# A change to a kernel

A Trainium2 kernel in raw Bass. Each change is traced through the code before it is run; then its result is given, and at the end why.

## The inputs

From the reference program:

~~~python
kernel_name = 'mk_adaln_d1_jaxref_r4_22f9aa'
~~~

The reference program's inputs, by name, type and shape:

~~~text
L0_attn_x: float32 [2, 1024, 512]
L0_attn_Wq: float32 [512, 512]
L0_attn_Wk: float32 [32, 512]
L0_attn_Wv: float32 [32, 512]
L0_attn_Wo: float32 [512, 512]
L0_attn_w_pre: float32 [512]
L0_attn_w_qn: float32 [32]
L0_attn_w_kn: float32 [32]
L0_ffn_router_weight: float32 [64, 512]
L0_ffn_e_bias: float32 [64]
L0_ffn_w_gate: float32 [64, 512, 176]
L0_ffn_w_up: float32 [64, 512, 176]
L0_ffn_w_down: float32 [64, 176, 512]
L0_ffn_sh_gate: float32 [512, 176]
L0_ffn_sh_up: float32 [512, 176]
L0_ffn_sh_down: float32 [176, 512]
L0_c: float32 [2, 512]
L0_wmod: float32 [512, 3072]
~~~

## The kernel

This version passes the check below. Parts that the changes do not touch are left out, as marked.

~~~python
import concourse.bass as bass
from concourse import mybir
from contextlib import ExitStack
B, S, D = 2, 1024, 512
H, HD = 16, 32
P = 128
NTOK = B * S
TPB = S // P
NT = NTOK // P
KC = D // P
GH = 4
NG = H // GH
E, EI, TOPK, GROUPS, TOPG = 64, 176, 8, 8, 4
CAP = 2 * 1024 * TOPK // E
HALVES = CAP // P
NSLOT = E * CAP
ROUTED_SCALE = 2.5
LN_EPS, RMS_EPS = 1e-5, 1e-6
EXTRA = CAP
IA = 112
IB = EI - IA
NSH = NTOK // CAP
TPF = 2
NF = NT // TPF
RING = 3
SERIAL = 4
ROUND = 6
ROUNDS = (E - 2) // ROUND
CW = 256
CT = CW // P
CPB = S // CW
NCHUNK = NTOK // CW
QK = 3 * HD + 2
RT = 4
XT = 4
NR = NT // RT
PROBS = 4
LAG = 2
LN_EXP_SET = 6
OFFSET = 6
FIRST, LAST = -3, NT + 4
C_ID = 0
C_COS = P
C_SIN = C_COS + TPB * HD
C_EROW = C_SIN + TPB * HD
C_TRI = C_EROW + E
C_TRASH = C_TRI + GROUPS * GROUPS
NCONST = C_TRASH + RT * TOPK
def build_program(nc, x, c_t, wmod, wq_t, wkv_t, wo_t, w_pre, w_qn, w_kn, router_t, e_bias,
                  gate_up, w_down, sh_gate_up, sh_down, consts, masks, tokids, slot_init, out):
    f32, f32r, bf16, i32 = mybir.dt.float32, mybir.dt.float32r, mybir.dt.bfloat16, mybir.dt.int32
    ALU, ACT, AX = mybir.AluOpType, mybir.ActivationFunctionType, mybir.AxisListType
    ds = bass.ds
    h2_dram = nc.dram_tensor("h2_dram", [NTOK + EXTRA, D + E], f32).ap()
    acc_dram = [nc.dram_tensor(f"acc_dram{p}", [NTOK + EXTRA, D], f32).ap() for p in range(2)]
    rows_dram = nc.dram_tensor("rows_dram", [B, 4 * D], f32).ap()
    slot_dram = nc.dram_tensor("slot_dram", [NSLOT + RT * TOPK * P, 1], i32).ap()
    ctx = ExitStack()
    with ctx:
        def sem(name):
            return ctx.enter_context(nc.semaphore(name))
        def sb(where, name, shape, dt=f32):
            return where.enter_context(nc.sbuf_tensor(name, shape, dt))
# ... lines 64 to 82 left out
        att = ExitStack()
# ... lines 84 to 100 left out
        mod_rows = sb(pre, "mod_rows", [B, 4, D])
        mask_s = sb(pre, "mask_s", [P, 2 * P])
        wqn_s = sb(pre, "wqn_s", [P, HD])
        wkn_s = sb(pre, "wkn_s", [P, HD])
# ... lines 105 to 111 left out
        RG = RT * GROUPS
# ... lines 113 to 131 left out
        sel_b = sb(att, "sel_b", [P, RT, E], bf16)
        selsum = sb(att, "selsum", [P, E])
        wts = sb(att, "wts", [P, RT, E])
        wsum = sb(att, "wsum", [P, RT])
        wrec = sb(att, "wrec", [P, RT])
        key8 = sb(att, "key8", [P, RT, TOPK])
        miss8 = sb(att, "miss8", [P, RT, TOPK])
        h2 = sb(att, "h2", [P, 2, D])
        h2T = sb(att, "h2T", [P, KC, P])
        sq = sb(att, "sq", [P, H + 1, HD])
        kT = sb(att, "kT", [P, B, S], f32r)
        v_sb = sb(att, "v_sb", [P, B, TPB, HD])
        sums_s = sb(att, "sums_s", [P, 2, CW])
        scratch = sb(att, "scratch", [P, D])
        st2 = sb(att, "st2", [P, 2, 6])
        mv2 = sb(att, "mv2", [P, 2, 2])
        ve2 = sb(att, "ve2", [P, 2])
        rstd2 = sb(att, "rstd2", [P, 2])
        oms = sb(att, "oms", [P, CT])
        orstd = sb(att, "orstd", [P, 2, CT])
        ssq = sb(att, "ssq", [P, H + 1])
        ms = sb(att, "ms", [P, H + 1])
        rr = sb(att, "rr", [P, H + 1])
        nmax = sb(att, "nmax", [P, 2, H])
        seen = sb(att, "seen", [P, E])
        seen_b = sb(att, "seen_b", [P, E], bf16)
        idx8 = sb(att, "idx8", [P, RT, TOPK], i32)
        pay = sb(att, "pay", [P, RT], i32)
        att.close()
        moe = ExitStack()
        fin_a = ExitStack()
        acc_a = sb(fin_a, "acc_a", [P, NF, TPF, D])
        fin_a.close()
        sh_gu = sb(moe, "sh_gu", [P, KC, 2 * EI])
        sh_d = sb(moe, "sh_d", [IA, 2, D])
        sh_gu_hi = sb(moe, "sh_gu_hi", [P, KC, 2 * EI], f32r)
        sh_gu_lo = sb(moe, "sh_gu_lo", [P, KC, 2 * EI], f32r)
        sh_d_hi = sb(moe, "sh_d_hi", [P, 2, D], f32r)
        sh_d_lo = sb(moe, "sh_d_lo", [IA, D], f32r)
        sh_end = sb(moe, "sh_end", [P, NF * TPF * D - 3 * KC * 2 * EI - 5 * D])
        fin_b = ExitStack()
        acc_b = sb(fin_b, "acc_b", [P, NF, TPF, D])
        fin_b.close()
        xg = [sb(moe, f"xg{r}", [P, HALVES, D + E]) for r in range(RING)]
        x_hi = [sb(moe, f"x_hi{p}", [P, KC, CAP], f32r) for p in range(2)]
        x_lo = [sb(moe, f"x_lo{p}", [P, KC, CAP], f32r) for p in range(2)]
        gact_a = [sb(moe, f"gact_a{p}", [IA, CAP]) for p in range(2)]
        gact_b = [sb(moe, f"gact_b{p}", [IB, CAP]) for p in range(2)]
        hid = sb(moe, "hid", [IA, 2, CAP])
# ... lines 181 to 193 left out
        ps = ctx.enter_context(nc.psum_tensor("ps", [P, 8, 512], f32))
        def pair(n):
            return ps[:, 2 * n:2 * n + 2, :]
        ga, sbias, cscale = (mods[:, n, :, :] for n in range(3))
        ident = con[:, C_ID:C_ID + P]
# ... lines 199 to 226 left out
        (s_var, s_rstd, s_xn, s_xT, s_hT, s_q, s_qk, s_square, s_rope, s_ms, s_rr, s_parts, s_pack, s_packT, s_mm,
         s_max, s_nmax, s_st, s_qT) = (sem("s_" + n) for n in (
             "var", "rstd", "xn", "xT", "hT", "q", "qk", "square", "rope", "ms", "rr", "parts", "pack", "packT", "mm",
             "max", "nmax", "st", "qT"))
        s_sc, s_exp, s_mask, s_pv, s_on, s_div = (sem("s_" + n) for n in ("sc", "exp", "mask", "pv", "on", "div"))
        s_rec, s_t2, s_hi2 = (sem("s_" + n) for n in ("rec", "t2", "hi2"))
# ... lines 233 to 245 left out
        def hold(eng, semaphore, value):
            eng.wait_ge(semaphore, value)
            eng.sem_inc(s_step, 1)
        def accumulator(e):
            return e % 2 if e < E - SERIAL else 1
        def adds_before(e, a):
            return sum(accumulator(k) == a for k in range(e))
        def xtile(t):
            return xres[:, t, :]
        def rows(b, tile):
            return tile[:, ds(b, 1), :].rearrange("p a n -> p (a n)")
        S_BANK, PV_BANK, Z_BANK, MAX_BANK, X_BANK, Y_BANK = 0, 2, 3, 4, 6, 7
        def heads_in(width):
            return min(GH, 512 // width)
        def pieces(i):
            width = (i + 1) * P
            if width <= 512:
                return H // heads_in(width)
            return H + H // heads_in(width - 512)
        def pieces_before(t):
            return sum(pieces(k % TPB) for k in range(t))
        def pieces_at(i, h):
            width = (i + 1) * P
            if width <= 512:
                k = heads_in(width)
                return [(h // k, h, k, 0, width)] if h % k == 0 else []
            k = heads_in(width - 512)
            found = [(h + h // k, h, 1, 0, 512)]
            if h % k == k - 1:
                found.append((h + h // k + 1, h + 1 - k, k, 512, width))
            return found
        def max_view(n, heads, width):
            bank = ps[:, MAX_BANK + n % 2, :].rearrange("p (a k) -> p a k", a=heads)
            return bank[:, :, 0:width]
        def keys(q):
            return CT * (q % CPB + 1)
        def steps_before(q):
            return sum(NG * keys(k) for k in range(q))
        def steps_at(m, lag=0):
            found = []
            for q in range(NCHUNK):
                start = (CT * q + CT) * H + OFFSET + lag
                for n in range(NG * keys(q)):
                    if start + n * CT * H // (NG * keys(q)) == m:
                        found.append((q, n // keys(q), n % keys(q)))
            return found
        def step_of(q, g, kt):
            return steps_before(q) + g * keys(q) + kt
        def masks_before(q, g, kt):
            return (q * NG + g) * CT + (kt - (keys(q) - CT))
        def first_query(q, kt):
            return max(0, kt - (keys(q) - CT)) * P
        def unit_bank(n):
            return ps[:, S_BANK + n % 2, :].rearrange("p (a k) -> p a k", a=2)
        SLOTTED = 16 * RT * TOPK
        ROUTE_AT = [(RT * r + 8) * H + 6 for r in range(NR)]
        FILL_AT = [(RT * r + 9) * H + 8 for r in range(NR)]
# ... lines 303 to 309 left out
            def load_x(c):
                sp.dma_start(xres[:, XT * c:XT * c + XT, :], xv[:, XT * c:XT * c + XT, :])\
                  .then_inc(s_x[c * XT // TPB], 16)
# ... lines 313 to 328 left out
            def store_weights(r):
                sp.wait_ge(s_wts, r + 1)
                sp.dma_start(h2_dram[r * RT * P:(r + 1) * RT * P, D:D + E].rearrange("(t p) e -> p t e", p=P),
                             wts[:, :, :]).then_inc(s_wts_out, 16)
# ... lines 333 to 348 left out
            def load_up(e, p):
                sp.dma_start(e_gu[p][:, :, :], gate_up[ds(e, 1), :, :, :].rearrange("a p c n -> p (a c) n"))\
                  .then_inc(s_wu[p], 16)
            def load_down(e, p):
                sp.dma_start(e_d[p][:, 0, :], w_down[ds(e, 1), 0:IA, :].rearrange("a i n -> (a i) n"))\
                  .then_inc(s_wd[p], 16)
                sp.dma_start(e_d[p][0:IB, 1, :], w_down[ds(e, 1), IA:EI, :].rearrange("a i n -> (a i) n"))\
                  .then_inc(s_wd[p], 16)
# ... lines 357 to 387 left out
        def _(pool):
            def inv_sqrt(dst, src, n):
                return pool.tensor_tensor(dst, src, mhalf[:, 0:n], ALU.pow)
            def fill_slots(r, k):
                if k == 0:
                    pool.wait_ge(s_pay, r + 1)
                ii, j = divmod(k, TOPK)
                pool.indirect_dma_start(
                    out=slot_dram, out_offset=bass.IndirectOffsetOnAxis(ap=idx8[:, ii, j:j + 1], axis=0),
                    in_=pay[:, ii:ii + 1], in_offset=None).then_inc(s_slot, 16)
            pool.memset(h2[:, :, :], 0.0).then_inc(s_zero, 1)
            for b in range(B):
# ... lines 400 to 405 left out
            def head_rms(t):
                pool.wait_ge(s_ms, t + 1)
                inv_sqrt(rr[:, :], ms[:, :], H + 1).then_inc(s_rr, 1)
            def tile_rstd(t):
                slot = t % 2
                pool.wait_ge(s_var2, t + 1)
                inv_sqrt(rstd2[:, slot:slot + 1], ve2[:, slot:slot + 1], 1).then_inc(s_rstd2, 1)
            def causal(q, g, kt):
                n = step_of(q, g, kt)
                pool.wait_ge(s_exp, 2 * n + 2)
                at = first_query(q, kt)
                tile = probs[:, n % PROBS, :, at:at + P]
                pool.affine_select(out=tile, in_=tile, compare_op=ALU.is_ge, fill=0.0, base=0,
                                   pattern=[[0, GH], [1, P]], channel_multiplier=-1).then_inc(s_mask, 1)
            def row_rms(q):
                pool.wait_ge(s_oms, q + 1)
                inv_sqrt(orstd[:, q % 2, :], oms[:, :], CT).then_inc(s_orstd, 1)
# ... lines 423 to 449 left out
            def gather(e):
                r = (e + NSH) % RING
                pool.wait_ge(s_xd, e + NSH - RING + 1)
                for h in range(HALVES):
                    at = e * HALVES + h
                    pool.indirect_dma_start(
                        out=xg[r][:, h, :], out_offset=None, in_=h2_dram,
                        in_offset=bass.IndirectOffsetOnAxis(ap=slots[:, at:at + 1], axis=0)).then_inc(s_eg[r], 16)
            def add_rows(e):
# ... lines 459 to 466 left out
                for h in range(HALVES):
                    at = e * HALVES + h
                    pool.indirect_dma_start(
                        out=acc_dram[a], out_offset=bass.IndirectOffsetOnAxis(ap=slots[:, at:at + 1], axis=0),
                        in_=y[e % 2][:, h, :], in_offset=None, compute_op=ALU.add).then_inc(s_added[a], 16)
            for e in range(RING + 1):
                gather(e)
# ... lines 474 to 478 left out
        def _(act):
            act.dma_start(con[:, :], consts).then_inc(s_small, 16)
            act.dma_start(mask_s[:, :], masks).then_inc(s_small, 16)
            act.dma_start(wpre[:, :], w_pre).then_inc(s_small, 16)
            act.dma_start(tokid[:, :], tokids).then_inc(s_small, 16)
# ... lines 484 to 492 left out
            def modulate(t):
                b = t // TPB
                act.wait_ge(s_xT, t + 1)
                if t:
                    act.wait_ge(s_q, t)
                for cc in range(KC):
                    last = act.activation(hT[:, cc, :], ps[:, X_BANK, cc * P:(cc + 1) * P], ACT.Identity,
                                          bias=mcol[:, 0, cc, b:b + 1], scale=mcol[:, 1, cc, b:b + 1])
                last.then_inc(s_hT, 1)
            def key_value_out(t):
                b, i = divmod(t, TPB)
                if t:
                    act.wait_ge(s_rope, t)
                act.wait_ge(s_kv, t + 1)
                act.activation(qk[:, H, :], ps[:, X_BANK, 0:HD], ACT.Copy)
                act.activation(v_sb[:, b, i, :], ps[:, X_BANK, HD:2 * HD], ACT.Copy).then_inc(s_kve, 1)
            def query_out(t):
                act.wait_ge(s_q, t + 1)
                act.activation(qk[:, 0:H, :], ps[:, Y_BANK, :].rearrange("p (h d) -> p h d", d=HD), ACT.Copy)\
                   .then_inc(s_qk, 1)
            def normalise(t):
                if t % TPB == 0:
                    act.wait_ge(s_rstd, t // TPB + 1)
                if t:
                    act.wait_ge(s_xT, t)
                act.activation(xn[:, :], xtile(t), ACT.Identity, bias=center[:, t:t + 1], scale=rstd[:, t:t + 1])\
                   .then_inc(s_xn, 1)
            def second_high(t):
                act.wait_ge(s_t2, t + 1)
                if t >= 2:
                    act.wait_ge(s_st, (t - 1) * NG)
                act.activation(qs[:, t % 2, :, HD:2 * HD].bitcast(f32r), t2[:, 0:H, :], ACT.Copy).then_inc(s_hi2, 1)
            def squares(t):
                act.wait_ge(s_kve, t + 1)
                act.wait_ge(s_qk, t + 1)
                act.activation(sq[:, :, :], qk[:, :, :], ACT.Square).then_inc(s_square, 1)
            def pack_out(t):
                b, i = divmod(t, TPB)
                act.wait_ge(s_pack, t + 1)
                if t >= 2:
                    act.wait_ge(s_mm, pieces_before(t - 1))
                act.activation(qpT[:, t % 2, :, :], ps[:, Y_BANK, :].rearrange("p (g t) -> p g t", t=P), ACT.Copy)
                act.activation(kT[0:QK, b, i * P:i * P + P], ps[0:QK, X_BANK, 0:P], ACT.Copy)
            def keys_out(t):
                i = t % TPB
                if t and i == 0:
                    act.wait_ge(s_mm, pieces_before(t))
                for j in range(GH):
                    r = slice(HD * j, HD * j + HD)
                    last = act.activation(kpad[r, j, i * P:i * P + P], ps[0:HD, X_BANK, 0:P], ACT.Copy)
                last.then_inc(s_packT, 1)
            def stack_out(t, q4):
                q = t // CT
                if q4 == 0 and t == CT:
                    act.wait_ge(s_rows_out, 16)
                if q4 == 0 and q >= 2:
                    act.wait_ge(s_sc, 2 * steps_before(q - 1))
                act.wait_ge(s_st, t * NG + q4 + 1)
                at = t % CT * P
                act.activation(qT[q % 2][0:QK, GH * q4:GH * q4 + GH, at:at + P],
                               ps[0:QK, X_BANK + q4 % 2, :].rearrange("p (g t) -> p g t", t=P), ACT.Copy).then_inc(s_qT, 1)
            def exponentials(q, g, kt):
                n, off = step_of(q, g, kt), first_query(q, kt)
                if n == 0:
                    act.wait_ge(s_rows_out, 16)
                if n >= PROBS:
                    act.wait_ge(s_pv, (n - PROBS) // 2 + 1)
                for pr in range(2):
                    act.wait_ge(s_sc, 2 * n + pr + 1)
                    act.activation(probs[:, n % PROBS, 2 * pr:2 * pr + 2, off:CW], unit_bank(2 * n + pr)[:, :, off:CW],
                                   ACT.Exp).then_inc(s_exp, 1)
            def copy_out(q, g):
                act.wait_ge(s_pv, step_of(q, g, keys(q) - 1) // 2 + 1)
                if q >= 2:
                    act.wait_ge(s_at, CT * (q - 1))
                if q * NG + g >= 2:
                    act.wait_ge(s_div, q * NG + g - 1)
                total = sums_s[:, g % 2, :]
                act.activation(total, ps[:, PV_BANK, CW:2 * CW], ACT.Ln)
                act.activation(oT[:, q % 2, g, :], ps[:, PV_BANK, 0:CW], ACT.Copy).then_inc(s_on, 1)
                act.wait_ge(s_on, q * NG + g + 1)
                act.activation(total, total, ACT.Exp, scale=-1.0).then_inc(s_rec, 1)
            def rows_T(t):
                if t:
                    act.wait_ge(s_lg, t)
                act.wait_ge(s_h2t, t + 1)
                act.activation(h2T[:, :, :], ps[:, Z_BANK, :].rearrange("p (c t) -> p c t", t=P), ACT.Copy)\
                   .then_inc(s_h2T, 1)
            def logits_out(t):
                if t >= RT:
                    act.wait_ge(s_exr, t // RT)
                act.wait_ge(s_lg, t + 1)
                act.activation(ex[:, t % RT, :], ps[:, Z_BANK, 0:E], ACT.Exp, scale=-1.0).then_inc(s_ex, 1)
# ... lines 586 to 626 left out
            def rows_hi(n, p):
                hold(act, s_gu, n + 1)
                act.wait_ge(s_T, n + 3)
                act.activation(x_hi[p][:, :, :].rearrange(flat), pair(0).rearrange(flat), ACT.Copy).then_inc(s_xa, 1)
            def gates(n, p):
                hold(act, s_hidden, n + 1)
                act.wait_ge(s_gu, n + 3)
                act.activation(gact_a[p][:, :], ps[0:IA, 2 + p, 0:CAP], ACT.Silu)
                act.activation(gact_b[p][:, :], ps[0:IB, 4 + p, 0:CAP], ACT.Silu).then_inc(s_act, 1)
            def hidden_hi(n, p):
                hold(act, s_dn, n + 1)
                act.wait_ge(s_hidden, n + 3)
                act.activation(hid_hi[p][0:IA, 0, :], hid[:, 0, :], ACT.Copy)
                for r in range(2):
                    last = act.activation(hid_hi[p][r * IB:(r + 1) * IB, 1, :], hid[0:IB, 1, :], ACT.Copy)
                last.then_inc(s_hh, 1)
            def split_down(hi, whole):
                act.activation(hi[0:IA, 0, :], whole[:, 0, :], ACT.Copy)
                return act.activation(hi[0:IB, 1, :], whole[0:IB, 1, :], ACT.Copy)
            def up_hi(e, p, loads):
                hold(act, s_gu, e + (NSH + 1))
                hold(act, s_wu[p], loads * 16)
                act.activation(e_gu_hi[p][:, :, :].rearrange(flat), e_gu[p][:, :, :].rearrange(flat), ACT.Copy)\
                   .then_inc(s_guh, 1)
            def down_hi(e, p, loads):
                hold(act, s_dn, e + (NSH + 1))
                hold(act, s_wd[p], loads * 32)
                split_down(e_d_hi[p], e_d[p]).then_inc(s_dh, 1)
# ... lines 655 to 661 left out
            def step(n, p):
                gates(n + 1, 1 - p)
                rows_hi(n + 2, p)
                hidden_hi(n + 1, 1 - p)
# ... lines 666 to 673 left out
            def weighted(e, p):
                hold(act, s_yfree, e + 1)
                hold(act, s_dn, e + NSH + 3)
                act.activation(y[p][:, 0, :], ps[:, 6, :], ACT.Copy,
                               scale=weight[:, ds(e * HALVES, 1)]).then_inc(s_ya, 1)
# ... lines 679 to 695 left out
        def _(pe):
# ... lines 697 to 707 left out
            def turn_x(t):
                pe.wait_ge(s_xn, t + 1)
                if t:
                    pe.wait_ge(s_kve, t)
                for cc in range(KC):
                    last = pe.transpose(ps[:, X_BANK, cc * P:(cc + 1) * P], xn[:, cc * P:(cc + 1) * P], ident)
                last.then_inc(s_xT, 1)
            def project_kv(t, cc):
                if cc == 0:
                    pe.wait_ge(s_hT, t + 1)
                    if t >= 2:
                        pe.wait_ge(s_packT, t - 1)
                    if t >= 3:
                        pe.wait_ge(s_qT, (t - 3) * NG + 3)
                last = pe.matmul(ps[:, X_BANK, 0:2 * HD], hT[:, cc, :], wkv[:, cc, :], start=(cc == 0),
                                 stop=(cc == KC - 1))
                if cc == KC - 1:
                    last.then_inc(s_kv, 1)
            def project_q(t, cc):
                if cc == 0 and t >= 3:
                    pe.wait_ge(s_qT, (t - 2) * NG)
                last = pe.matmul(ps[:, Y_BANK, :], hT[:, cc, :], wq[:, cc, :], start=(cc == 0), stop=(cc == KC - 1))
                if cc == KC - 1:
                    last.then_inc(s_q, 1)
            def pack(t):
                pe.wait_ge(s_parts, t + 1)
                pe.wait_ge(s_hT, min(t + 3, NT))
                pe.wait_ge(s_kve, min(t + 2, NT))
                pe.wait_ge(s_qk, min(t + 2, NT))
                if t >= 2:
                    pe.wait_ge(s_qT, (t - 1) * NG)
                pe.transpose(ps[0:QK, X_BANK, 0:P], ks[:, :], ident)
                for g in range(NG):
                    last = pe.transpose(ps[:, Y_BANK, g * P:(g + 1) * P],
                                        t2[:, GH * g:GH * g + GH, :].rearrange("p j d -> p (j d)"), ident)
                last.then_inc(s_pack, 1)
            def row_max(t, h):
                i = t % TPB
                for n, first, heads, lo, hi in pieces_at(i, h):
                    if n == 0:
                        pe.wait_ge(s_packT, t + 1)
                    n += pieces_before(t)
                    if n >= 2:
                        pe.wait_ge(s_max, n - 1)
                    view, diagonal = max_view(n, heads, hi - lo), hi == (i + 1) * P
                    for a in range(heads):
                        last = pe.matmul(view[:, a, :], qpT[:, t % 2, (first + a) // GH, :],
                                         kpad[:, (first + a) % GH, lo:hi], start=(a == 0),
                                         stop=(a == heads - 1 and not diagonal))
                    if diagonal:
                        last = pe.matmul(view[:, :, hi - lo - P:hi - lo], ident_b[:, :],
                                         bias_b[:, :].unsqueeze(1).to_broadcast([P, heads, P]), start=False, stop=True)
                    last.then_inc(s_mm, 1)
            def stack(t, q4):
                if q4 == 0:
                    pe.wait_ge(s_nmax, t + 1)
                    pe.wait_ge(s_hi2, t + 1)
                    pe.wait_ge(s_packT, min(t + 2, NT))
                if q4 >= 2:
                    pe.wait_ge(s_qT, t * NG + q4 - 1)
                for j in range(GH):
                    last = pe.transpose(ps[0:QK, X_BANK + q4 % 2, j * P:(j + 1) * P], qs[:, t % 2, GH * q4 + j, :], ident)
                last.then_inc(s_st, 1)
            def scores(q, g, kt):
                b, off, n = q // CPB, first_query(q, kt), step_of(q, g, kt)
                if g == 0 and kt == 0:
                    pe.wait_ge(s_qT, CT * (q + 1) * NG)
                for pr in range(2):
                    if 2 * n + pr >= 2:
                        pe.wait_ge(s_exp, 2 * n + pr - 1)
                    head = GH * g + 2 * pr
                    pe.matmul(unit_bank(2 * n + pr)[:, :, off:CW], kT[0:QK, b, kt * P:kt * P + P],
                              qT[q % 2][0:QK, head:head + 2, off:CW], start=True, stop=True).then_inc(s_sc, 1)
            def values(q, g, k):
                b, n, last_pair = q // CPB, step_of(q, g, 2 * k), keys(q) // 2 - 1
                if k == 0 and q * NG + g:
                    pe.wait_ge(s_on, q * NG + g)
                if k == last_pair:
                    pe.wait_ge(s_mask, masks_before(q, g, 2 * k + 1) + 1)
                else:
                    pe.wait_ge(s_exp, 2 * n + 4)
                for at in (0, CW):
                    for kt in (2 * k, 2 * k + 1):
                        off = first_query(q, kt)
                        for j in range(GH):
                            last = pe.matmul(ps[HD * j:HD * j + HD, PV_BANK, at + off:at + CW],
                                             v_sb[:, b, kt, :] if at == 0 else ones[:, :],
                                             probs[:, (n + kt % 2) % PROBS, j, off:CW], start=(kt == 0 and at == 0),
                                             stop=(kt == keys(q) - 1 and at == CW))
                last.then_inc(s_pv, 1)
            def gram(q):
                pe.wait_ge(s_div, (q + 1) * NG)
                if q:
                    pe.wait_ge(s_ex, CT * q)
                for j in range(CT):
                    for g in range(NG):
                        rows_q = oT[:, q % 2, g, j * P:(j + 1) * P]
                        last = pe.matmul(ps[:, Z_BANK, j * P:(j + 1) * P], rows_q, rows_q, start=(g == 0),
                                         stop=(g == NG - 1))
                last.then_inc(s_oss, 1)
            def out_project(t, half):
                q, j = divmod(t, CT)
                if half == 0 and j == 0:
                    pe.wait_ge(s_oms, q + 1)
                if half == 0 and j:
                    pe.wait_ge(s_ex, t)
                for g in (2 * half, 2 * half + 1):
                    last = pe.matmul(ps[:, Z_BANK, :], oT[:, q % 2, g, j * P:(j + 1) * P], wo[:, g, :], start=(g == 0),
                                     stop=(g == NG - 1))
                if half:
                    last.then_inc(s_at, 1)
            def turn(t):
                pe.wait_ge(s_h2, t + 1)
                if t and t % RT == 0:
                    pe.wait_ge(s_posr, t // RT)
                for cc in range(KC):
                    last = pe.transpose(ps[:, Z_BANK, cc * P:(cc + 1) * P], h2[:, t % 2, cc * P:(cc + 1) * P], ident)
                last.then_inc(s_h2t, 1)
            def logits(t):
                pe.wait_ge(s_h2T, t + 1)
                for cc in range(KC):
                    last = pe.matmul(ps[:, Z_BANK, 0:E], h2T[:, cc, :], rw[:, cc, :], start=(cc == 0), stop=(cc == KC - 1))
                last.then_inc(s_lg, 1)
            def count(r):
                pe.wait_ge(s_sel, r + 1)
                if r < NR - 1:
                    pe.wait_ge(s_atd, RT * (r + 1) + 1)
                else:
                    pe.wait_ge(s_ex, NT)
                for i in range(RT):
                    dst = ps[:, Z_BANK, i * E:(i + 1) * E]
                    pe.matmul(dst, ones_b[:, :], seen_b[:, :], start=True, stop=False)
                    for before in range(i):
                        pe.matmul(dst, ones_b[:, :], sel_b[:, before, :], start=False, stop=False)
                    last = pe.matmul(dst, upper_b[:, :], sel_b[:, i, :], start=False, stop=True)
                last.then_inc(s_pos, 1)
            def modulation_row(n, k):
                if k == 0:
                    pe.wait_ge(s_rows_in[n // 2], 16)
                last = pe.matmul(ps[0:B, n, :], silu_c[:, k, :], wmod_b[:, k, n * D:(n + 1) * D], start=(k == 0),
                                 stop=(k == KC - 1))
                if k == KC - 1:
                    last.then_inc(s_mod, 1)
# ... lines 851 to 897 left out
            def turn_rows(n, r, arrived, loads):
                pe.wait_ge(s_xa, n)
                pe.wait_ge(s_xd, n)
                pe.wait_ge(arrived[r], loads * 32)
                for cc in range(KC):
                    for h in range(HALVES):
                        col = (cc % 2) * CAP + h * P
                        last = pe.transpose(ps[:, cc // 2, col:col + P], xg[r][:, h, cc * P:(cc + 1) * P], ident)
                last.then_inc(s_T, 1)
            def up(n, p, w_hi, w_lo):
# ... lines 908 to 913 left out
                def products(to, k):
                    dst, col, wide = to
                    w, rows_t = parts[k]
                    for cc in range(KC):
                        last = pe.matmul(dst, w[:, cc, col:col + wide], rows_t[:, cc, :],
                                         start=(k == 0 and cc == 0), stop=(k == 2 and cc == KC - 1))
                    return last
                for to in (both, gate):
                    for k in range(2):
# ... lines 923 to 929 left out
            def down(n, p, w_hi, w_lo):
                pe.wait_ge(s_hid, n + 1)
                pe.wait_ge(s_ya, n)
                pe.wait_ge(s_yd, n)
                products = ((hid_hi[p][0:IA, 0, :], w_hi[0:IA, 0, :]), (hid_hi[p][:, 1, :], w_hi[:, 1, :]),
                            (hid_hi[p][0:IA, 0, :], w_lo[:, :]), (hid_lo[p][0:IA, 0, :], w_hi[0:IA, 0, :]),
                            (hid_lo[p][:, 1, :], w_hi[:, 1, :]))
                for h in range(HALVES):
                    for k, (left, w) in enumerate(products):
                        last = pe.matmul(ps[:, 6 + h, :], left[:, h * P:(h + 1) * P], w, start=(k == 0),
                                         stop=(k == len(products) - 1))
                last.then_inc(s_dn, 1)
            def turn_shared(n):
                turn_rows(n, n % RING, s_xg, n // RING + 1)
# ... lines 944 to 951 left out
            def expert_up(e, p):
                pe.wait_ge(s_gul, e + 1)
                up(e + NSH, p, e_gu_hi[p], e_gu_lo[p])
            def expert_down(e, p):
                pe.wait_ge(s_dl, e + 1)
                down(e + NSH, p, e_d_hi[p], e_d_lo[p])
            def expert_step(e, k, loads):
                expert_up(e + 1, 1 - k % 2)
                turn_rows(e + (NSH + 2), (k + NSH + 2) % RING, s_eg, loads)
                expert_down(e, k % 2)
# ... lines 962 to 974 left out
                expert_down(E - 2 + p, p)
        @block.vector
        def _(dve):
            dve.memset(kpad[:, :, :].bitcast(f32), 0.0)
            dve.memset(ones[:, :], 1.0)
            dve.memset(ones_b[:, :], 1.0)
            dve.memset(mhalf[:, :], -0.5)
            dve.memset(seen[:, :], 0.0)
            dve.memset(seen_b[:, :], 0.0)
            def statistics(b):
                dve.wait_ge(s_x[b], 16 * (TPB // XT))
                for t in range(b * TPB, (b + 1) * TPB):
                    dve.bn_stats(st[:, t, :], xres[:, t, :])
                dve.drain()
                for t in range(b * TPB, (b + 1) * TPB):
                    dve.bn_aggr(mv[:, t, :], st[:, t, :])
                dve.drain()
                tiles = slice(b * TPB, (b + 1) * TPB)
                dve.tensor_scalar(center[:, tiles], mv[:, tiles, 0], -1.0, None, ALU.mult)
                dve.tensor_scalar(ve[:, tiles], mv[:, tiles, 1], LN_EPS, None, ALU.add).then_inc(s_var, 1)
            statistics(0)
            dve.wait_ge(s_small, 112)
            dve.tensor_copy(ident_b[:, :], ident)
            dve.tensor_copy(bias_b[:, :], mask_s[:, 0:P])
            dve.tensor_copy(upper_b[:, :], mask_s[:, P:2 * P])
            dve.drain()
            dve.memset(ks[:, 3 * HD:QK], 1.0)
            dve.scalar_tensor_tensor(wkq[:, :], wqn_s[:, :], float(HD) ** -0.5, wkn_s[:, :], ALU.mult, ALU.mult)
            dve.drain()
            dve.sem_inc(s_ready, 1)
            dve.wait_ge(s_mod, 1)
            cols = ps[:, 0, 0:2 * KC * B].rearrange("p (m c b) -> p m c b", m=2, c=KC)
            dve.tensor_copy(mcol[:, 0, :, :], cols[:, 0, :, :])
            dve.tensor_scalar(mcol[:, 1, :, :], cols[:, 1, :, :], 1.0, None, ALU.add).then_inc(s_modv, 1)
            def modulation_row(n):
                dve.wait_ge(s_mod, n + 2)
                src, dst = ps[0:B, n, :], mod_rows[:, n, :]
                if n == 1:
                    dve.tensor_copy(dst, src)
                elif n == 2:
                    dve.tensor_scalar(dst, src, 1.0, None, ALU.add)
                else:
                    dve.drain()
                    dve.tensor_scalar(gate_t[:, :], src, 0.0, 0.5, ALU.is_ge, ALU.subtract)
                    dve.drain()
                    dve.scalar_tensor_tensor(gate_a[:, :], gate_t[:, :], 2.0, src, ALU.mult, ALU.mult)
                    dve.drain()
                    dve.tensor_scalar(gate_a[:, :], gate_a[:, :], 0.25, 2.0, ALU.max, ALU.mult)
                    dve.drain()
                    dve.tensor_tensor(dst, gate_t[:, :], gate_a[:, :], ALU.mult)
# ... lines 1025 to 1028 left out
            def rotate(t, n):
# ... lines 1030 to 1045 left out
                elif n == 2:
                    dve.wait_ge(s_square, t + 1)
                    dve.reduce_sum(ssq[:, :], sq[:, :, :], AX.X).then_inc(s_rope, 1)
                    dve.drain()
                    dve.tensor_scalar(ms[:, :], ssq[:, :], 1.0 / HD, RMS_EPS, ALU.mult, ALU.add).then_inc(s_ms, 1)
                else:
                    dve.drain()
                    dve.tensor_tensor(t1[:, :, :], t1[:, :, :], t2[:, :, :], ALU.add)
            def split(t, n):
                q_parts = qs[:, t % 2, :, :]
                dve.drain()
                if n == 0:
                    dve.wait_ge(s_rr, t + 1)
                    dve.tensor_tensor(t2[:, :, :], t1[:, :, :], rr[:, :].unsqueeze(2).to_broadcast([P, H + 1, HD]),
                                      ALU.mult).then_inc(s_t2, 1)
                elif n == 1:
                    if t >= 2:
                        dve.wait_ge(s_st, (t - 1) * NG)
                    dve.tensor_copy(q_parts[:, :, 0:HD].bitcast(f32r), t2[:, 0:H, :])
                    dve.tensor_tensor(t1[:, H, :], t2[:, H, :], wkq[:, :], ALU.mult)
                elif n == 2:
                    if t:
                        dve.wait_ge(s_pack, t)
                    dve.tensor_copy(ks[:, 0:HD].bitcast(f32r), t1[:, H, :])
                    dve.tensor_copy(ks[:, 2 * HD:3 * HD].bitcast(f32r), t1[:, H, :])
                else:
                    dve.tensor_tensor(q_parts[:, :, 2 * HD:3 * HD].bitcast(f32r), t2[:, 0:H, :], q_parts[:, :, 0:HD],
                                      ALU.subtract)
                    dve.tensor_tensor(ks[:, HD:2 * HD].bitcast(f32r), t1[:, H, :], ks[:, 0:HD], ALU.subtract)\
                       .then_inc(s_parts, 1)
            def row_max(t, h):
                i = t % TPB
                for n, first, heads, lo, hi in pieces_at(i, h):
                    n += pieces_before(t)
                    dve.wait_ge(s_mm, n + 1)
                    dve.tensor_reduce(nmax[:, 1 if lo else 0, first:first + heads], max_view(n, heads, hi - lo), AX.X, ALU.max,
                                      negate=True).then_inc(s_max, 1)
            def end_max(t):
                q_parts = qs[:, t % 2, :, :]
                dve.drain()
                if t % TPB >= 4:
                    dve.tensor_tensor(nmax[:, 0, :], nmax[:, 0, :], nmax[:, 1, :], ALU.min)
                    dve.drain()
                dve.tensor_copy(q_parts[:, :, 3 * HD].bitcast(f32r), nmax[:, 0, :])
                dve.drain()
                dve.tensor_tensor(q_parts[:, :, 3 * HD + 1].bitcast(f32r), nmax[:, 0, :], q_parts[:, :, 3 * HD],
                                  ALU.subtract).then_inc(s_nmax, 1)
                dve.drain()
            def divide(q, g):
                dve.wait_ge(s_rec, q * NG + g + 1)
                dve.tensor_tensor(oT[:, q % 2, g, :], oT[:, q % 2, g, :], sums_s[:, g % 2, :], ALU.mult).then_inc(s_div, 1)
            def mean_square(q):
                dve.wait_ge(s_oss, q + 1)
                dve.drain()
                for j in range(CT):
                    dve.tensor_tensor_reduce(scratch[:, j * P:(j + 1) * P], ps[:, Z_BANK, j * P:(j + 1) * P], ident, 1.0, 0.0,
                                             ALU.mult, ALU.add, oms[:, j:j + 1])
                dve.drain()
                dve.tensor_scalar(oms[:, :], oms[:, :], 1.0 / D, RMS_EPS, ALU.mult, ALU.add).then_inc(s_oms, 1)
            def residual(t, n):
                q, j = divmod(t, CT)
                slot, xt = t % 2, xtile(t)
                dve.drain()
                if n == 0:
                    if t == 0:
                        dve.wait_ge(s_gates, 32)
                    dve.wait_ge(s_orstd, q + 1)
                    dve.wait_ge(s_at, t + 1)
                    dve.scalar_tensor_tensor(scratch[:, :], ps[:, Z_BANK, :], orstd[:, q % 2, j:j + 1], ga[:, t // TPB, :],
                                             ALU.mult, ALU.mult).then_inc(s_atd, 1)
                    dve.drain()
                    dve.tensor_tensor(xt, xt, scratch[:, :], ALU.add)
                else:
                    dve.bn_stats(st2[:, slot, :], xt)
                    dve.drain()
                    dve.bn_aggr(mv2[:, slot, :], st2[:, slot, :])
                    dve.drain()
                    dve.tensor_scalar(ve2[:, slot:slot + 1], mv2[:, slot, 1:2], LN_EPS, None, ALU.add).then_inc(s_var2, 1)
            def shift(t):
                slot, b = t % 2, t // TPB
                row = h2[:, slot, :]
                dve.wait_ge(s_rstd2, t + 1)
                if t == 0:
                    dve.wait_ge(s_init, 48)
                if t >= 2:
                    dve.wait_ge(s_h2_out[slot], 16 * (t // 2))
                    dve.wait_ge(s_h2t, t - 1)
                dve.scalar_tensor_tensor(row, xtile(t), mv2[:, slot, 0:1], cscale[:, b, :], ALU.subtract, ALU.mult)
                dve.drain()
                dve.scalar_tensor_tensor(row, row, rstd2[:, slot:slot + 1], sbias[:, b, :], ALU.mult, ALU.add).then_inc(s_h2, 1)
            all_e = [P, RT, E]
            grp = [P, RT, GROUPS, GROUPS]
# ... lines 1138 to 1141 left out
            def route(r, n):
# ... lines 1143 to 1145 left out
                if n == 0:
                    dve.wait_ge(s_ex, RT * (r + 1))
                    dve.tensor_scalar(biased[:, :, :], ex[:, :, :], 1.0, None, ALU.add).then_inc(s_exr, 1)
                elif n == 1:
                    dve.reciprocal(score[:, :, :], biased[:, :, :])
                elif n == 2:
                    dve.tensor_tensor(biased[:, :, :], score[:, :, :], ebias[:, :].unsqueeze(1).to_broadcast(all_e), ALU.add)
                elif n == 3:
                    dve.tensor_tensor(hi4[:, :, :], v[:, :, 0:4], v[:, :, 4:8], ALU.max)
                    dve.tensor_tensor(lo4[:, :, :], v[:, :, 0:4], v[:, :, 4:8], ALU.min)
                elif n == 4:
                    dve.tensor_tensor(hi2[:, :, :], hi4[:, :, 0:2], hi4[:, :, 2:4], ALU.max)
                    dve.tensor_tensor(mid2[:, :, :], hi4[:, :, 0:2], hi4[:, :, 2:4], ALU.min)
                    dve.tensor_tensor(lo2[:, :, :], lo4[:, :, 0:2], lo4[:, :, 2:4], ALU.max)
                elif n == 5:
                    dve.tensor_tensor(lo2[:, :, :], lo2[:, :, :], mid2[:, :, :], ALU.max)
                    dve.tensor_tensor(hi1[:, :], hi2[:, :, 0], hi2[:, :, 1], ALU.max)
                    dve.tensor_tensor(mid1[:, :], hi2[:, :, 0], hi2[:, :, 1], ALU.min)
                elif n == 6:
                    dve.tensor_tensor(lo1[:, :], lo2[:, :, 0], lo2[:, :, 1], ALU.max)
                elif n == 7:
                    dve.tensor_tensor(lo1[:, :], lo1[:, :], mid1[:, :], ALU.max)
                elif n == 8:
                    dve.tensor_tensor(gs.rearrange("p t g -> p (t g)"), hi1[:, :], lo1[:, :], ALU.add)
                elif n == 9:
                    other, own = gs.unsqueeze(2).to_broadcast(grp), gs.unsqueeze(3).to_broadcast(grp)
# ... lines 1172 to 1175 left out
                elif n == 11:
                    dve.tensor_tensor(cmp_a[:, :, :, :], cmp_a[:, :, :, :], cmp_b[:, :, :, :], ALU.add)
                elif n == 12:
                    dve.reduce_sum(grank[:, :, :], cmp_a[:, :, :, :], AX.X)
                elif n == 13:
                    dve.tensor_scalar(grank[:, :, :], grank[:, :, :], float(TOPG), None, ALU.is_lt)
                elif n == 14:
                    dve.tensor_tensor(masked[:, :, :].rearrange("p t (g m) -> p t g m", m=GROUPS),
                                      biased[:, :, :].rearrange("p t (g m) -> p t g m", m=GROUPS),
                                      grank[:, :, :].unsqueeze(3).to_broadcast(grp), ALU.mult)
                elif n == 15:
                    for ii in range(RT):
                        dve.max(top8[:, ii, :], masked[:, ii, :])
                elif n == 16:
                    for ii in range(RT):
                        dve.match_replace(marked[:, ii, :], top8[:, ii, :], masked[:, ii, :], -3e38)
                elif n == 17:
                    dve.tensor_scalar(sel_b[:, :, :], marked[:, :, :], -3e38, None, ALU.is_equal).then_inc(s_sel, 1)
                    dve.tensor_scalar(sel[:, :, :], marked[:, :, :], -3e38, None, ALU.is_equal)
                elif n == 18:
                    if r:
                        dve.wait_ge(s_wts_out, 16 * r)
                    dve.tensor_tensor(wts[:, :, :], score[:, :, :], sel[:, :, :], ALU.mult)
                    dve.reduce_sum(selsum[:, :], sel[:, :, :].rearrange("p t e -> p e t"), AX.X)
                elif n == 19:
                    dve.reduce_sum(wsum[:, :], wts[:, :, :], AX.X)
                    dve.tensor_tensor(seen[:, :], seen[:, :], selsum[:, :], ALU.add)
                elif n == 20:
                    dve.tensor_scalar(wsum[:, :], wsum[:, :], 1e-20, None, ALU.add)
                elif n == 21:
                    dve.reciprocal(wrec[:, :], wsum[:, :])
# ... lines 1207 to 1216 left out
                elif n == 25:
                    dve.scalar_tensor_tensor(key[:, :, :], pos[:, :, :], float(P), hv, ALU.mult, ALU.add)
                elif n == 26:
                    dve.tensor_tensor(key[:, :, :], key[:, :, :], erow.unsqueeze(1).to_broadcast(all_e), ALU.add)
                elif n == 27:
                    dve.tensor_tensor(key[:, :, :], key[:, :, :], valid, ALU.mult)
                elif n == 28:
                    for ii in range(RT):
                        dve.max(key8[:, ii, :], key[:, ii, :])
                elif n == 29:
                    if r:
# ... lines 1228 to 1233 left out
            COUNTED, ROUTED = 23, 31
# ... lines 1235 to 1281 left out
            flat = "p a n -> p (a n)"
            def lo_part(dst, whole, hi):
                return dve.tensor_tensor(dst[:, :, :].rearrange(flat), whole[:, :, :].rearrange(flat),
                                         hi[:, :, :].bitcast(f32).rearrange(flat), ALU.subtract)
            def rows_lo(n, p):
                dve.wait_ge(s_xa, n + 1)
                lo_part(x_lo[p], pair(0), x_hi[p]).then_inc(s_xd, 1)
            def hidden(n, p):
                dve.wait_ge(s_hh, n)
                dve.wait_ge(s_act, n + 1)
                dve.tensor_tensor(hid[:, 0, :], gact_a[p][:, :], ps[0:IA, 2 + p, CAP:2 * CAP], ALU.mult)
                dve.tensor_tensor(hid[0:IB, 1, :], gact_b[p][:, :], ps[IB:2 * IB, 4 + p, 0:CAP], ALU.mult)\
                   .then_inc(s_hidden, 1)
            def hidden_lo(n, p):
                dve.wait_ge(s_hh, n + 1)
                dve.tensor_tensor(hid_lo[p][0:IA, 0, :], hid[:, 0, :], hid_hi[p][0:IA, 0, :].bitcast(f32), ALU.subtract)
                dve.tensor_tensor(hid_lo[p][0:IB, 1, :], hid[0:IB, 1, :], hid_hi[p][0:IB, 1, :].bitcast(f32), ALU.subtract)\
                   .then_inc(s_hid, 1)
                dve.drain()
            def up_lo(e, p):
                dve.wait_ge(s_guh, e + 1)
                lo_part(e_gu_lo[p], e_gu[p], e_gu_hi[p]).then_inc(s_gul, 1)
            def down_lo(e, p):
                dve.wait_ge(s_dh, e + 1)
                dve.tensor_tensor(e_d_lo[p][:, :], e_d[p][:, 0, :], e_d_hi[p][0:IA, 0, :].bitcast(f32), ALU.subtract)
                dve.tensor_tensor(e_d_hi[p][IB:2 * IB, 1, :], e_d[p][0:IB, 1, :], e_d_hi[p][0:IB, 1, :].bitcast(f32),
                                  ALU.subtract)\
                   .then_inc(s_dl, 1)
            def take_weights(e, r):
                dve.wait_ge(s_xa, e + (NSH + 1))
                dve.tensor_copy(weight[:, ds(e * HALVES, HALVES)], xg[r][:, :, ds(e + D, 1)].rearrange("p h a -> p (h a)"))
            def step(n, p, expert=None, r=None):
                hidden(n + 1, 1 - p)
                if expert is not None:
                    take_weights(expert, r)
                rows_lo(n + 2, p)
                hidden_lo(n + 1, 1 - p)
            def shared_out(n, p, b):
                dve.wait_ge(s_gb, 16 * B)
                dve.wait_ge(s_dn, n + 3)
                for h, done in enumerate((s_ya, s_yd)):
                    dve.tensor_tensor(y[p][:, h, :], ps[:, 6 + h, :], b, ALU.mult).then_inc(done, 1)
                dve.drain()
                for h in range(HALVES):
                    xt = xtile(n * HALVES + h)
                    dve.tensor_tensor(xt, xt, y[p][:, h, :], ALU.add)
                dve.drain()
# ... lines 1329 to 1349 left out
            def weighted(e, p):
                dve.wait_ge(s_yfree, e + 1)
                dve.wait_ge(s_dn, e + NSH + 3)
                dve.tensor_scalar(y[p][:, 1, :], ps[:, 7, :], weight[:, ds(e * HALVES + 1, 1)], None,
                                  ALU.mult).then_inc(s_yd, 1)
            def expert_step(e, k):
                p = k % 2
                up_lo(e + 2, p)
                down_lo(e + 1, 1 - p)
                step(e + NSH, p, e + 2, (k + NSH + 2) % RING)
                weighted(e, p)
            def add_gated(c, arrived, acc):
                dve.wait_ge(arrived[c], 16)
                part = acc[:, c, :, :]
                dve.tensor_tensor(part, part, gb[:, c // (NF // B), :].unsqueeze(1).to_broadcast([P, TPF, D]), ALU.mult)
                dve.drain()
                xc = xres[:, TPF * c:TPF * c + TPF, :]
                return dve.tensor_tensor(xc, xc, part, ALU.add)
# ... lines 1368 to 1401 left out
    slot = (NTOK + (np.arange(E * HALVES) % HALVES)[None, :] * P + p[:, None]).astype(np.int32)
    return con, masks, tokid, slot
def kernel(**inputs):
# ... lines 1405 to 1409 left out
    con, masks, tokid, slot = shape_constants(np)
# ... lines 1411 to 1434 left out
    args = [nc.dram_tensor(f"in_{n}", v.shape, mybir.dt.from_np(v.dtype), kind="ExternalInput").ap()
            for n, v in arrays.items()]
    out = nc.dram_tensor("out", (NTOK, D), mybir.dt.float32, kind="ExternalOutput").ap()
# ... lines 1438 to 1441 left out
~~~

## The check

Each version is built for the chip and then run in the instruction-level simulator with its race detector on. The run must end, and the outputs must be finite and agree with the reference within bounds. A version can fail by a data race, a semaphore race, a deadlock, NaN or inf, wrong values, a read of memory that it has not written, or a refusal by the build. The simulator fills memory that was never written with NaN and refuses most reads of bytes that still belong to an earlier tile.

## Change 1, to the kernel above

~~~diff
--- before.py
+++ after.py
@@ -153,6 +153,8 @@
         ms = sb(att, "ms", [P, H + 1])
         rr = sb(att, "rr", [P, H + 1])
         nmax = sb(att, "nmax", [P, 2, H])
+        bias_w = sb(att, "bias_w", [P, 512], bf16)
+        biased_s = sb(att, "biased_s", [P, 2, 512], bf16)
         seen = sb(att, "seen", [P, E])
         seen_b = sb(att, "seen_b", [P, E], bf16)
         idx8 = sb(att, "idx8", [P, RT, TOPK], i32)
@@ -274,6 +276,8 @@
             if h % k == k - 1:
                 found.append((h + h // k + 1, h + 1 - k, k, 512, width))
             return found
+        def biased_by_pe(i, hi):
+            return hi == (i + 1) * P and heads_in(hi if hi <= 512 else hi - 512) > 1
         def max_view(n, heads, width):
             bank = ps[:, MAX_BANK + n % 2, :].rearrange("p (a k) -> p a k", a=heads)
             return bank[:, :, 0:width]
@@ -749,7 +753,7 @@
                     n += pieces_before(t)
                     if n >= 2:
                         pe.wait_ge(s_max, n - 1)
-                    view, diagonal = max_view(n, heads, hi - lo), hi == (i + 1) * P
+                    view, diagonal = max_view(n, heads, hi - lo), biased_by_pe(i, hi)
                     for a in range(heads):
                         last = pe.matmul(view[:, a, :], qpT[:, t % 2, (first + a) // GH, :],
                                          kpad[:, (first + a) % GH, lo:hi], start=(a == 0),
@@ -996,6 +1000,8 @@
             dve.wait_ge(s_small, 112)
             dve.tensor_copy(ident_b[:, :], ident)
             dve.tensor_copy(bias_b[:, :], mask_s[:, 0:P])
+            dve.tensor_copy(bias_w[:, 512 - P:512], mask_s[:, 0:P])
+            dve.memset(bias_w[:, 0:512 - P], 0.0)
             dve.tensor_copy(upper_b[:, :], mask_s[:, P:2 * P])
             dve.drain()
             dve.memset(ks[:, 3 * HD:QK], 1.0)
@@ -1078,18 +1084,25 @@
                 for n, first, heads, lo, hi in pieces_at(i, h):
                     n += pieces_before(t)
                     dve.wait_ge(s_mm, n + 1)
-                    dve.tensor_reduce(nmax[:, 1 if lo else 0, first:first + heads], max_view(n, heads, hi - lo), AX.X, ALU.max,
-                                      negate=True).then_inc(s_max, 1)
+                    view, top = max_view(n, heads, hi - lo), nmax[:, 1 if lo else 0, first:first + heads]
+                    if hi == (i + 1) * P and heads == 1:
+                        slot = first % 2
+                        if slot == 0:
+                            dve.drain()
+                        dve.tensor_tensor_reduce(biased_s[:, slot, 0:hi - lo], view[:, 0, :], bias_w[:, 512 - (hi - lo):512], 1.0, -3e38,
+                                                 ALU.add, ALU.max, top).then_inc(s_max, 1)
+                    else:
+                        dve.tensor_reduce(top, view, AX.X, ALU.max).then_inc(s_max, 1)
             def end_max(t):
                 q_parts = qs[:, t % 2, :, :]
                 dve.drain()
                 if t % TPB >= 4:
-                    dve.tensor_tensor(nmax[:, 0, :], nmax[:, 0, :], nmax[:, 1, :], ALU.min)
+                    dve.tensor_tensor(nmax[:, 0, :], nmax[:, 0, :], nmax[:, 1, :], ALU.max)
                     dve.drain()
-                dve.tensor_copy(q_parts[:, :, 3 * HD].bitcast(f32r), nmax[:, 0, :])
+                dve.tensor_scalar(q_parts[:, :, 3 * HD].bitcast(f32r), nmax[:, 0, :], -1.0, None, ALU.mult)
                 dve.drain()
-                dve.tensor_tensor(q_parts[:, :, 3 * HD + 1].bitcast(f32r), nmax[:, 0, :], q_parts[:, :, 3 * HD],
-                                  ALU.subtract).then_inc(s_nmax, 1)
+                dve.scalar_tensor_tensor(q_parts[:, :, 3 * HD + 1].bitcast(f32r), nmax[:, 0, :], -1.0, q_parts[:, :, 3 * HD],
+                                         ALU.mult, ALU.subtract).then_inc(s_nmax, 1)
                 dve.drain()
             def divide(q, g):
                 dve.wait_ge(s_rec, q * NG + g + 1)
~~~

### Trace

1. The hunks in diff order.
 - Allocation: `bias_w` [P, 512] bf16 (1024 B per partition) and `biased_s` [P, 2, 512] bf16 (2048 B) enter `att` after `nmax`. `seen`, `seen_b`, `idx8` and `pay` move up 3072 B.
 - Helper: `biased_by_pe(i, hi)`, indices only.
 - PE `row_max`: `diagonal` is now `biased_by_pe(i, hi)`, which touches banks 4 and 5 and the `stop` flag.
 - DVE setup: a copy into `bias_w[:, 384:512]` and a memset of `bias_w[:, 0:384]`.
 - DVE `row_max`: single-head diagonal pieces use `tensor_tensor_reduce`; the others reduce without `negate`. `s_max` is still incremented.
 - `end_max`: `min` becomes `max`, and the sign moves into the two `q_parts` writes.

2. Which pieces lose the PE bias? `heads_in` gives 4 for 128, 2 for 256, 1 for 384 and 1 for 512.
 - i=0: one kind of piece, width 128, 4 heads, PE bias kept.
 - i=1: width 256, 2 heads, kept.
 - i=2 and i=3: widths 384 and 512, 1 head, moved to DVE.
 - i=4: (0, 512) is not diagonal since 512 != 640; (512, 640) has 4 heads and is kept.
 - i=5: (512, 768) has 2 heads and is kept.
 - i=6 and i=7: (512, 896) and (512, 1024) have 1 head and are moved.
 The DVE condition `hi == (i + 1) * P and heads == 1` selects exactly i=2, 3 and the second pieces of i=6, 7. For i=6 the tuple is `(h + h // k + 1, h + 1 - k, k, 512, width)` with k=1, so `first` = h and `heads` = 1. Every diagonal piece gets one bias from exactly one engine.

3. PE flags. With one head and `diagonal` False, the matmul has `start=True` and `stop=(a == heads - 1 and not diagonal)` = True, and `last` is that matmul, carrying `.then_inc(s_mm, 1)`. Kept diagonals still close with the identity matmul. The increment count per piece is unchanged at one.

4. Is the bias aligned with the keys? The old form added `bias_b` to columns `hi - lo - P:hi - lo`, with rows as queries, because the identity product leaves rows in place. The new operand is `bias_w[:, 512 - (hi - lo):512]`. At width 384 it is columns 128:512: 256 zeros and then the mask at 384:512, over view columns 256:384. At width 512 it is 384 zeros and then the mask over 384:512. Both match. The mask constant is built in `shape_constants`, which is partly left out; it already passed through a bf16 product with an identity, whose zeros would make NaN of an infinity, so it is finite. The bf16 values are the ones `bias_b` holds.

5. Operands of `tensor_tensor_reduce`. `view[:, 0, :]` is [P, w] in PSUM, fp32; `bias_w` is [P, w] in SBUF; the output is [P, w] in SBUF bf16; `top` = `nmax[:, 0 or 1, first:first + 1]` is [P, 1] fp32. Only one tensor input is in PSUM, and the Trainium skill's PSUM page permits a VectorE instruction at most one. The argument order follows `mean_square`: out, two inputs, 1.0, a start value, two ops, and the accumulator. A start of -3e38 lies below every row's diagonal score, so it never wins. Could a bf16 output be refused as low-precision accumulation? The accumulator target is fp32 and the op is max rather than a sum; the Trainium skill does not describe such a check. This stays a small doubt.

6. Does bf16 rounding harm the maximum? Even if the max were taken on rounded values, it only feeds columns `3 * HD` and `3 * HD + 1` of `q_parts`, the shift before `ACT.Exp`. `copy_out` takes `Ln` of the summed probabilities and `divide` multiplies by their reciprocal, so a slightly different shift cancels. Values do not drift materially.

7. Signs. Formerly `nmax` held -max and the halves merged by `min`; now it holds +max and merges by `max`. The halves merge for i >= 4, where both slots are filled: slot 1 by pieces with `lo` = 512, slot 0 by (0, 512). Column `3 * HD` gets -1 * nmax rounded to f32r. Column `3 * HD + 1` gets (nmax * -1) - q_parts[3 * HD], the same residue as before. Both are `bitcast(f32r)` writes, and the drain between them remains.

8. Same-engine hazards on `biased_s`. At h=0, slot 0, a drain precedes the write. At h=1, slot 1: the previous slot-1 write is from before the h=0 drain. At h=2 a drain covers both earlier writes. At h=14 there is a drain, and h=15 uses slot 1. For i=6 and 7 the non-diagonal `tensor_reduce` sits between and touches only `nmax[:, 0, ...]`. `end_max` begins with a drain, so every accumulator column is visible before the merge, and its last drain precedes the next tile's writes. Nobody reads `biased_s`.

9. Cross-engine order on banks 4 and 5. DVE waits `s_mm >= n + 1` before reading. PE waits `s_max >= n - 1` before piece n, so piece n-2 has been read. At n=2 that is 1, and at the last piece the same relation holds. The accumulator op carries `.then_inc(s_max, 1)` on itself, so completion releases the bank. The added drains only wait for DVE's own earlier work, so no cycle forms.

10. `bias_w` at setup. The copy reads `mask_s` after `dve.wait_ge(s_small, 112)`, beside the existing copy to `bias_b`. The memset and the copy cover 0:384 and 384:512, disjoint and complete. `dve.drain()` follows before any `row_max`.

11. Can the new buffers lie over `pre`, whose `mask_s` and `mod_rows` are live early? The closing of `pre` is in a left-out part. `bias_w` starts where `seen` used to start (or within its padding), and `seen` was memset before any wait on DVE and had to survive until `route`. A `pre` tensor loaded during setup could not share those bytes in the passing version, and addresses rise from there. The new tensors and the moved ones therefore clear `pre` on that reading.

12. Overlap with `moe`, allocated after `att.close()`. `idx8` and `pay` live until the last `fill_slots`, and they move up 3072 B. Does an expert or shared weight load land there before the last routing? The load waits (lines 333 to 348, 357 to 387) and tensors at 181 to 193 are left out, so this cannot be settled from the printed lines. The new buffers themselves die at the last `row_max`, well before the end of routing.

13. Space. Growth is 3072 B per partition in `att`, and many `att` tensors are unprinted, so no total can be formed. The printed `moe` tensors are large as well, which suggests `att` need not be the only peak, without proving it.

14. Weighing. Masking coverage, alignment, signs, flags, semaphore counts and `biased_s` reuse all hold. The riskiest new access is the double-buffered `biased_s` write, closed by `if slot == 0: dve.drain()`. What remains are unseen matters: the shifted `idx8` and `pay` against early `moe` loads, the space total, and an operand check on the bf16 output. No printed line shows a fault, so the forecast is that this version passes.

Verdict before the run: it passes the check (chance of passing: 77 in 100).

### Result

The version passed the check. It also gave the right result on a Trainium2 chip.

## Why change 1 passed

A near version failed with a data race:

~~~text
RaceCondition: Single-core race (core 0)
WRITE(biased_s) without proper synchronization with prior op WRITE(biased_s) which is DVE instruction #126, but this WRITE is only synchronized with DVE instructions through #124.
Prior Instruction I-9324 : DVE TENSOR_TENSOR_REDUCE_ADD_MAX wait:S[s_mm]>=15 out=[dt.bfloat16@biased_s_set:[[512, 128], [1, 384]], dt.float32@nmax_set+2:[[32, 128], [1, 1]]] in=[dt.float32@ps_set+2048:[[4096, 128], [1, 384]], dt.bfloat16@bias_w_set+128:[[512, 128], [1, 384]], -300000000000000000000000000000000000000, 1] isa_opcode=174 verify=True op_name=TENSOR_TENSOR_REDUCE_ADD_MAX rd1_en=True subdim=0 shape=CustomDveShape.TTSS imm2=0.0 row=1 perf_max=0 stateful=False 
[cut]
~~~

From that version to this one:

~~~diff
--- before.py
+++ after.py
@@ -155,5 +155,5 @@
         nmax = sb(att, "nmax", [P, 2, H])
         bias_w = sb(att, "bias_w", [P, 512], bf16)
-        biased_s = sb(att, "biased_s", [P, 512], bf16)
+        biased_s = sb(att, "biased_s", [P, 2, 512], bf16)
         seen = sb(att, "seen", [P, E])
         seen_b = sb(att, "seen_b", [P, E], bf16)
@@ -1087,5 +1087,8 @@
                     view, top = max_view(n, heads, hi - lo), nmax[:, 1 if lo else 0, first:first + heads]
                     if hi == (i + 1) * P and heads == 1:
-                        dve.tensor_tensor_reduce(biased_s[:, 0:hi - lo], view[:, 0, :], bias_w[:, 512 - (hi - lo):512], 1.0, -3e38,
+                        slot = first % 2
+                        if slot == 0:
+                            dve.drain()
+                        dve.tensor_tensor_reduce(biased_s[:, slot, 0:hi - lo], view[:, 0, :], bias_w[:, 512 - (hi - lo):512], 1.0, -3e38,
                                                  ALU.add, ALU.max, top).then_inc(s_max, 1)
                     else:
~~~

The easiest place to break was the throwaway output of `dve.tensor_tensor_reduce(biased_s[:, slot, 0:hi - lo], ...)`. Nothing reads it, but successive heads write it on the Vector engine, and at i=2 and i=3 the `s_mm` wait between those writes does not cover the write of the head just before.

The near version had one `biased_s` row and no drain. Its message reports a WRITE of `biased_s` against an earlier WRITE of `biased_s`, DVE instruction #126, with synchronisation only through #124. The prior instruction waits `s_mm>=15` and writes `nmax_set+2`. Tiles 0 and 1 have 4 + 8 = 12 pieces, so `n + 1 = 15` is tile 2, head 2. The second writer is likely head 3; the message does not name it.

Here head 2 writes slot 0 and head 3 writes slot 1, so they share no bytes. A slot is written again two heads later, and `if slot == 0: dve.drain()` runs at every even head. The old slot 0 write precedes that drain, and so does the old slot 1 write.

The deciding rule comes from the message: the checker wants two Vector-engine writes of the same bytes ordered, and queue order does not count. The `nmax` columns differ per head, and `end_max` begins with `dve.drain()` before it reads them.

The trace in hindsight. The forecast was right. Step 8 decided it: it walked heads 0, 1, 2, 14 and 15 and closed `biased_s` on the two slots and the even-head drain, the lines by which the near version differs. The message also confirms step 4's slice: `bias_w_set+128` with 384 elements is `bias_w[:, 128:512]`. The pass settles step 5's doubt about the bf16 output, step 13's space total, and, for this run, step 12's doubt about the moved `idx8` and `pay`. Steps 11, 12 and 13 rested on left-out allocations and load waits; step 11's argument from the early memset of `seen` is an inference, not a printed address.

To carry over. When a Vector reduction gains an elementwise output that nobody reads, check the write-after-write on that scratch: follow each slot to its next reuse and find a drain or wait that covers the earlier write.
